# A change to a kernel

A Trainium2 kernel in raw Bass. Each change is traced through the code before it is run; then its result is given, and at the end why.

## The inputs

From the reference program:

~~~python
kernel_name = 'mk_lm_tower_d1_tok_ids256_r4_24edc1'
~~~

The reference program's inputs, by name, type and shape:

~~~text
x: int32 [64, 128]
fside_BS_t: float32 [64, 128]
L0_tok_weight: float32 [64, 256]
L0_attn_Wq: float32 [64, 512]
L0_attn_Wk: float32 [64, 512]
L0_attn_Wv: float32 [64, 512]
L0_attn_Wo: float32 [512, 64]
L0_ffn_router_w1: float32 [64, 32]
L0_ffn_router_b1: float32 [32]
L0_ffn_router_w2: float32 [32, 6]
L0_ffn_router_b2: float32 [6]
L0_ffn_expert_w1: float32 [6, 64, 64]
L0_ffn_expert_b1: float32 [6, 64]
L0_ffn_expert_w2: float32 [6, 64, 64]
L0_ffn_expert_b2: float32 [6, 64]
L0_ffn_expert_w3: float32 [6, 64, 64]
L0_ffn_expert_b3: float32 [6, 64]
~~~

## The kernel

This version passes the check below. Parts that the changes do not touch are left out, as marked.

~~~python
from contextlib import ExitStack
import concourse.bass as bass
from concourse import mybir
F32 = mybir.dt.float32
F32R = mybir.dt.float32r
BF16 = mybir.dt.bfloat16
I32 = mybir.dt.int32
ALU = mybir.AluOpType
ACT = mybir.ActivationFunctionType
AX = mybir.AxisListType
P = 128
D = 64
HEADS = 8
NV = 256
VK = NV // P
NB = 64
S = 128
E = 6
PAIRS = E // 2
EPS = 1e-5
SCALE = float(D) ** 0.5
CG = 8
NG = NV // CG
FB = 16
NF = D // FB
UG = 8
UNITS = NF * NG // UG
UPF = NG // UG
GS_RING, G2_RING, BD_RING = 3, 4, 3
UH = UG // 2
NC = 16
BH = NB // 2
BEHIND = 5
FIRST = 16
PARTS = ((0, 0, NB), (1, 0, NB), (2, 0, FIRST), (2, FIRST, NB))
HEAD_ORDER = (0, 2, 4, 6, 1, 3, 5, 7)
T_BANKS = (2, 3, 4, 0)
BANK_ORDER = (0, 2, 1, 3)
QT = 4
TB = 8
STEPS = NB // TB
TOK = TB * S
HT = TOK // 2
RT = 15
LAG = 1
Z = 3
GROWS = 2 * Z * Z * E
RING = 4
H_RING = 5
C_ID, C_IOTA, C_MASK, C_SEL, C_BM, C_TIE, C_CA, C_CB, C_END = (
    0, 128, 130, 138, 156, 161, 197, 197 + NC, 197 + 2 * NC)
A_BITS, B_BITS = 0x33, 0xCC
def home(r, m):
    return 4 * (m // 2) + 2 * r + m % 2
def build(nc, x_flat, x_t, consts, tab, wk, wqt, wvt, wo, rw1, rb1, rw2, rb2,
          w1, b1, w2, b2, w3, b3, out):
    vo_dram = nc.dram_tensor("vo_scratch", (NV, HEADS, D), F32, kind="Internal").ap()
    parts_dram = nc.dram_tensor("parts_scratch", (RING, Z * E, TOK), BF16, kind="Internal").ap()
    gate_dram = nc.dram_tensor("gate_scratch", (RING, E, TOK), F32, kind="Internal").ap()
    ids_dram = nc.dram_tensor("ids_scratch", (1, NB * S), BF16, kind="Internal").ap()
    with ExitStack() as ctx:
        def sem(name):
            return ctx.enter_context(nc.semaphore(name))
        def sb(name, shape, dt=F32, where=ctx):
            return where.enter_context(nc.sbuf_tensor(name, shape, dt))
        PS = ctx.enter_context(nc.psum_tensor("PS", [P, 8, 512], F32))
        cst = sb("cst", [P, C_END])
        ident = cst[:, C_ID:C_ID + P]
# ... lines 69 to 77 left out
        b1_s, nb2_s = sb("b1_s", [P, 2, PAIRS]), sb("nb2_s", [P, PAIRS])
        W2s = sb("W2s", [P, PAIRS, 2, D])
        W3s = sb("W3s", [P, PAIRS, D])
        BB = sb("BB", [GROWS, 2, D], BF16)
# ... lines 82 to 84 left out
        A = sb("A", [P, NG // 2, NV], F32, att)
        VOr = sb("VOr", [P, NG // 2, D], F32, att)
        BD = [sb(f"BD{i}", [P, UH, QT, FB], F32, att) for i in range(BD_RING)]
# ... lines 88 to 108 left out
        WVO = sb("WVO", [P, HEADS, D], F32, setup)
        VOs = sb("VOs", [P, VK, HEADS * D], F32, setup)
        kT = sb("kT", [P, 4, NV], F32, setup)
        TS = sb("TS", [P, NG, CG, HEADS], F32, setup)
# ... lines 113 to 118 left out
        OH = [sb(f"OH{i}", [P, VK, TOK], BF16) for i in range(2)]
# ... lines 120 to 123 left out
        nrm = sb("nrm", [P, TB // 2, 2, D])
        st = sb("st", [P, 4, TB])
        X2 = [sb(f"X2{i}", [P, HT]) for i in range(RING)]
        RH = sb("RH", [P, TOK // 4])
# ... lines 128 to 132 left out
        rt = sb("rt", [P, 8, TB])
        GT = [sb(f"GT{i}", [TB * E, P]) for i in range(2)]
        WB = [sb(f"WB{i}", [P, PAIRS, TOK]) for i in range(RING)]
        GR = sb("GR", [TB * E, P])
        GZ = [sb(f"GZ{i}", [TB * E, Z, P], BF16) for i in range(2)]
        GP = [sb(f"GP{i}", [GROWS, HT], BF16) for i in range(RING)]
        H1 = [sb(f"H1{q}", [P, TOK]) for q in range(PAIRS)]
        H2g = [sb(f"H2g{q}", [P, TOK]) for q in range(PAIRS)]
        OT = sb("OT", [P, HT])
        Y = [sb(f"Y{i}", [P, TB, D]) for i in range(2)]
# ... lines 143 to 160 left out
        cut_dve, cut_act, cut_pool = (sem(n) for n in ("cut_dve", "cut_act", "cut_pool"))
        ln_dve, ln_act, ln_pool = sem("ln_dve"), sem("ln_act"), sem("ln_pool")
        x_ps, x_sb, rh_ps, rh_sb = (sem(n) for n in ("x_ps", "x_sb", "rh_ps", "rh_sb"))
        rl_ps, rt_dve, ex_act, gate_ready, gt_ps, gt_sb = (sem(n) for n in (
            "rl_ps", "rt_dve", "ex_act", "gate_ready", "gt_ps", "gt_sb"))
        gate_st = [sem(f"gate_st{i}") for i in range(2)]
        wb_ld = [[sem(f"wb_ld{i}{q}") for q in range(PAIRS)] for i in range(RING)]
        gp_ld = [sem(f"gp_ld{i}") for i in range(RING)]
        parts_ok, parts_st = sem("parts_ok"), [sem(f"parts_st{i}") for i in range(2)]
        lower_done = sem("lower_done")
        over_ps, over_sb = sem("over_ps"), sem("over_sb")
        l1_ps, h1_sb, l2_ps, h2_sb, l3_ps, ot_sb, y_ps, y_sb = (sem(n) for n in (
            "l1_ps", "h1_sb", "l2_ps", "h2_sb", "l3_ps", "ot_sb", "y_ps", "y_sb"))
        y_st = [sem(f"y_st{i}") for i in range(2)]
        B_G, B_LG, B_O, B_OT = 0, 4, 4, 6
        B_H, B_X, B_L1, B_L2, B_Y = 0, 1, 3, 5, 7
        C_RL = TOK // 4
        def x_load(eng, i):
            eng.dma_start(xb[i % 2][:], ids_dram[:, i * TOK:(i + 1) * TOK].broadcast_to([P, TOK]))\
               .then_inc(x_ld[i % 2], 16)
# ... lines 181 to 194 left out
        def bank_sent(eng, n, m):
            eng.wait_ge(sent[n % GS_RING][m], 16 * (n // GS_RING + 1))
        def wb_count(s, q):
            return 32 * (s // RING + 1 - (s % RING == 0 and q == 0))
        def part_of(tab, i):
            return tab[:, :, i * TB:(i + 1) * TB, :].rearrange("p k b f -> p k (b f)")
        def upper(ap):
            return ap.bitcast(BF16).rearrange("p k b (f two) -> p k b f two", two=2)[:, :, :, :, 1]
        def last_of(ap, i):
            return ap[:, :, i * TB:(i + 1) * TB, (NF - 1) * FB:]
        def two_banks(b):
            return PS[:, b:b + 2, :].rearrange("p b n -> p (b n)")
        def l2_bank(q):
            return B_X if q == 2 else B_L2
        def place(n):
            return (4 * ((n - BEHIND) // 4), (n - BEHIND) % 4) if n >= BEHIND else (0, -1)
        def part_of_table(ap, p, k):
            q, b0, b1 = PARTS[p]
            return ap[:, k, b0:b1, q * FB:(q + 1) * FB]
        def o_bank(m):
            return B_O + m % 2 if m < 4 * NF - 2 else B_G + m % 2
        def over(ap, n):
            return ap.unsqueeze(2).broadcast_to([ap.shape[0], ap.shape[1], n])
        def head_pair(ap, b):
            h = HEAD_ORDER[2 * b]
            return ap[:, :, :, h:h + 3:2].rearrange("p g c h -> p h g c")
        block = ctx.enter_context(nc.Block())
        @block.sync
        def _(sp):
# ... lines 224 to 251 left out
            x_load(sp, 2)
            sp.wait_ge(oh_b, VK * 2)
            x_load(sp, 3)
            for i in range(STEPS + LAG):
                if i < STEPS:
                    if i + 4 < STEPS:
                        sp.wait_ge(oh_b, VK * (i + 3))
                        x_load(sp, i + 4)
                    sp.wait_ge(gt_sb, i + 1)
                    if i >= RING:
                        for q in range(PAIRS):
                            if wb_count(i - RING, q):
                                sp.wait_ge(wb_ld[i % RING][q], wb_count(i - RING, q))
                        sp.wait_ge(gp_ld[i % RING], 32 * (i // RING))
                    sp.dma_start(gate_dram[i % RING].rearrange("e (t k) -> (e t) k", k=S),
                                 GT[i % 2][:]).then_inc(gate_st[i % 2], 16)
                    sp.wait_ge(parts_ok, 4 * (i + 1))
                    sp.dma_start(parts_dram[i % RING].rearrange("(z e) (t k) -> (e t) z k", z=Z, k=S),
                                 GZ[i % 2][:]).then_inc(parts_st[i % 2], 16)
                    sp.wait_ge(gate_st[i % 2], 16 * (i // 2 + 1))
                    if i >= RING:
                        sp.wait_ge(h2_sb, PAIRS * (i - RING + 1))
                    for q in range(i == 0, PAIRS):
                        for e in range(2):
                            src = gate_dram[i % RING][2 * q + e:2 * q + e + 1].broadcast_to([D, TOK])
                            sp.dma_start(WB[i % RING][e * D:(e + 1) * D, q, :], src).then_inc(wb_ld[i % RING][q], 16)
                    sp.wait_ge(parts_st[i % 2], 16 * (i // 2 + 1))
                    if i >= RING:
                        sp.wait_ge(l3_ps, i - RING + 1)
                    for u in range(2):
                        src = parts_dram[i % RING][:, u * HT:(u + 1) * HT]
                        sp.dma_start(GP[i % RING][u * Z * Z * E:(u + 1) * Z * Z * E, :],
                                     src.unsqueeze(0).broadcast_to([Z, Z * E, HT])).then_inc(gp_ld[i % RING], 16)
                if i >= LAG:
                    s = i - LAG
                    sp.wait_ge(y_sb, s + 1)
                    sp.dma_start(out[s * TB:(s + 1) * TB].rearrange("t p f -> p t f"),
                                 Y[s % 2][:]).then_inc(y_st[s % 2], 16)
            for i in range(2):
                sp.wait_ge(y_st[i], 16 * (STEPS // 2))
        @block.gpsimd
        def _(pool):
# ... lines 294 to 306 left out
            def cut(i):
                pool.tensor_tensor(rem_s[1][:], last_of(Htab[:], i), last_of(upper(Htab[:]), i), ALU.subtract)\
                    .then_inc(cut_pool, 1)
                pool.wait_ge(cut_pool, 3 * i - 2)
                pool.tensor_copy(last_of(Hmid[:], i), rem_s[1][:]).then_inc(cut_pool, 1)
                pool.wait_ge(cut_pool, 3 * i - 1)
                pool.tensor_tensor(last_of(Hlo[:], i), rem_s[1][:], last_of(Hmid[:], i), ALU.subtract)\
                    .then_inc(cut_pool, 1)
            def normalise(i):
                pool.wait_ge(ln_dve, 4 * i + 3)
                pool.wait_ge(cut_pool, 3 * min(i + 1, STEPS - 1))
                if i >= 2:
                    pool.wait_ge(parts_ok, 4 * (i - 1))
                pool.tensor_scalar(st[:, 2, :], st[:, 1, :], EPS, None, ALU.add).then_inc(ln_pool, 1)
                pool.wait_ge(ln_pool, 2 * i + 1)
                pool.tensor_tensor(st[:, 3, :], st[:, 2, :], mhalf[:], ALU.pow).then_inc(ln_pool, 1)
            def gate_parts(i):
                n = 4 * i
                pool.wait_ge(gt_sb, i + 1)
                pool.wait_ge(ln_pool, 2 * min(i + 2, STEPS))
                if i == 0:
                    pool.wait_ge(cut_pool, 9)
                else:
                    pool.wait_ge(parts_ok, n)
                if i >= 2:
                    pool.wait_ge(parts_st[i % 2], 16 * (i // 2))
                g, z = GT[i % 2], GZ[i % 2]
                pool.tensor_copy(z[:, 0], g[:]).then_inc(parts_ok, 1)
                pool.wait_ge(parts_ok, n + 1)
                pool.tensor_tensor(GR[:], g[:], z[:, 0], ALU.subtract).then_inc(parts_ok, 1)
                pool.wait_ge(parts_ok, n + 2)
                pool.tensor_copy(z[:, 1], GR[:]).then_inc(parts_ok, 1)
                pool.wait_ge(parts_ok, n + 3)
                pool.tensor_tensor(z[:, 2], GR[:], z[:, 1], ALU.subtract).then_inc(parts_ok, 1)
            cut(1)
            pool.wait_ge(cut_pool, 3)
            normalise(0)
            pool.wait_ge(ln_pool, 2)
            pool.wait_ge(h_tab, NF * 4 * VK + VK)
            cut(2)
            for i in range(STEPS):
                if i + 1 < STEPS:
                    normalise(i + 1)
                if i == 0:
                    pool.wait_ge(ln_pool, 4)
                    cut(3)
                gate_parts(i)
                if i >= 1 and i + 3 < STEPS:
                    pool.wait_ge(parts_ok, 4 * (i + 1))
                    cut(i + 3)
        @block.scalar
        def _(act):
            act.dma_start(wvt_s[:], wvt.rearrange("(q p) d -> p q d", p=P)).then_inc(ld_v, 16)
# ... lines 360 to 382 left out
            def scores(r):
                act.wait_ge(lg_ps, r + 1)
                act.activation(A[:, r * UH:(r + 1) * UH, :].rearrange("p g a -> p (g a)"),
                               two_banks(B_LG + 2 * (r % 2)), ACT.Sigmoid, scale=SCALE).then_inc(a_ready, 1)
# ... lines 387 to 425 left out
            def relu1(s, q):
                act.wait_ge(l1_ps, PAIRS * s + q + 1)
                if s >= 1:
                    act.wait_ge(l2_ps, PAIRS * (s - 1) + q + 1)
                for u in range(2):
                    ins = act.activation(H1[q][:, u * HT:(u + 1) * HT], PS[:, B_L1 + u, :], ACT.Relu,
                                         bias=b1_s[:, u, q:q + 1])
                ins.then_inc(h1_sb, 1)
            def take_h(i):
                act.wait_ge(h_ps, i + 1)
                if i >= H_RING:
                    act.wait_ge(y_sb, i - H_RING + 1)
                act.activation(H2[i % H_RING][:].rearrange("p t f -> p (t f)"), PS[:, B_H, :], ACT.Copy)\
                   .then_inc(h_sb, 1)
            def squares(i):
                act.wait_ge(ln_dve, 4 * i + 2)
                act.activation(sq[:], xc[:], ACT.Square, scale=1.0 / SCALE).then_inc(ln_act, 1)
            def rows_out(i):
                act.wait_ge(x_ps, i + 1)
                if i >= RING:
                    act.wait_ge(l1_ps, PAIRS * (i - RING + 1))
                act.activation(X2[i % RING][:], PS[:, B_X, :], ACT.Copy).then_inc(x_sb, 1)
            def hidden_out(i):
                act.wait_ge(rh_ps, i + 1)
                if i >= 1:
                    act.wait_ge(rl_ps, i)
                act.activation(RH[:].rearrange("p (u k) -> p u k", u=2), PS[:, B_X:B_X + 2, 0:S], ACT.Relu, bias=rb1_s[:, 0:1]).then_inc(rh_sb, 1)
            def gates_out(i):
                act.wait_ge(gt_ps, i + 1)
                if i >= 2:
                    act.wait_ge(gate_st[i % 2], 16 * (i // 2))
                    act.wait_ge(parts_ok, 4 * (i - 2) + 2)
                act.activation(GT[i % 2][:], PS[0:TB * E, B_H, 0:P], ACT.Copy).then_inc(gt_sb, 1)
# ... lines 459 to 466 left out
            squares(1)
            hidden_out(0)
            relu1(0, 0)
            for i in range(STEPS + LAG):
                a, b, s, ahead = i < STEPS, i >= LAG, i - LAG, i + 1 < STEPS
                if s == 0:
                    relu1(0, 2)
                if s > 0:
                    relu1(s, 1)
                if a:
                    act.wait_ge(rt_dve, RT * i + 4)
                    act.activation(ex[:], ex[:], ACT.Exp).then_inc(ex_act, 1)
                if i + 2 < STEPS:
                    take_h(i + 2)
                if i == 0:
                    relu1(0, 1)
                if a:
                    act.wait_ge(rt_dve, RT * i + 11)
                    act.activation(rt[:, 5, :], rt[:, 4, :], ACT.Exp).then_inc(ex_act, 1)
                if s > 0:
                    relu1(s, 2)
                if a and b:
                    gates_out(i)
                if 1 <= s + 1 < STEPS:
                    relu1(s + 1, 0)
                if ahead:
                    rows_out(i + 1)
                if i == 0:
                    gates_out(0)
                    for u in range(2):
                        act.wait_ge(over_ps, u + 1)
                        act.activation(WB[0][:, 0, u * HT:(u + 1) * HT], PS[:, (B_Y, B_H)[u], :], ACT.Copy)\
                           .then_inc(over_sb, 1)
                    hidden_out(1)
                if i + 2 < STEPS:
                    squares(i + 2)
                if b:
                    act.wait_ge(l3_ps, s + 1)
                    act.activation(OT[:], PS[:, B_Y, :], ACT.Copy).then_inc(ot_sb, 1)
                if b and ahead:
                    hidden_out(i + 1)
        @block.tensor
        def _(pe):
            pe.wait_ge(ld_v, 16)
            pe.wait_ge(ld_o, 16)
# ... lines 512 to 668 left out
            def keep_warm(n):
                any_bits = cst[:].bitcast(BF16)
                for _ in range(n):
                    pe.matmul(PS[:, B_L1, 0:448], any_bits[:, 0:P], any_bits[:, 0:448], start=True, stop=True)
            def gather(i):
                pe.wait_ge(oh_b, VK * (i + 1))
                if i >= 1:
                    pe.wait_ge(cut_pool, 3 * i)
                if i * TB == FIRST:
                    pe.wait_ge(h_tab, NF * 4 * VK + VK)
                if i >= 1:
                    pe.wait_ge(h_sb, i)
                if i >= 3:
                    pe.wait_ge(gt_sb, i - 2)
                if i == 3:
                    pe.wait_ge(over_sb, 2)
                high = upper(Htab[:])[:, :, i * TB:(i + 1) * TB].rearrange("p k b f -> p k (b f)")
                parts = (high, part_of(Hmid, i), part_of(Hlo, i))
                for t in range(TB):
                    for k in range(VK):
                        for x, part in enumerate(parts):
                            ins = pe.matmul(PS[:, B_H, t * D:(t + 1) * D], OH[i % 2][:, k, t * S:(t + 1) * S],
                                            part[:, k, t * D:(t + 1) * D], start=(k == 0 and x == 0),
                                            stop=(k == 1 and x == 2))
                ins.then_inc(h_ps, 1)
# ... lines 694 to 708 left out
                ins.then_inc(h_ps, 1)
            def turn_rows(i):
                pe.wait_ge(ln_dve, 4 * i + 4)
                if i > LAG:
                    pe.wait_ge(h2_sb, PAIRS * (i - LAG))
                for j in range(TB // 2):
                    ins = pe.transpose(PS[:, B_X, j * P:(j + 1) * P], nrm[:, j].rearrange("p u d -> p (u d)"), ident)
                ins.then_inc(x_ps, 1)
            def hidden(i):
                pe.wait_ge(x_sb, i + 1)
                if i == 0:
                    pe.wait_ge(ld_r, 64)
                if i >= 1:
                    pe.wait_ge(rh_sb, i)
                    pe.wait_ge(rt_dve, RT * (i - 1) + 1)
                for j in range(4):
                    for u in range(2):
                        rows = slice(u * D, (u + 1) * D)
                        ins = pe.matmul(PS[32 * j:32 * j + 32, B_X + u, 0:S], R1[rows, :],
                                        X2[i % RING][rows, j * S:(j + 1) * S],
                                        start=True, stop=True, skip_group_check=True)
                ins.then_inc(rh_ps, 1)
            def router(i):
                pe.wait_ge(rh_sb, i + 1)
                for c in range(2):
                    ins = pe.matmul(PS[:, B_X + 1, C_RL + c * 4 * E:C_RL + (c + 1) * 4 * E], RH[:, c * P:(c + 1) * P], R2[:],
                                    start=True, stop=True)
                ins.then_inc(rl_ps, 1)
            def turn_gates(i):
                pe.wait_ge(gate_ready, i + 1)
                if i >= 1:
                    pe.wait_ge(gt_sb, i)
                pe.wait_ge(h_sb, min(i + 3, STEPS))
                pe.transpose(PS[0:D, B_H, 0:P], gate[:], ident).then_inc(gt_ps, 1)
            def gates_over(u):
                if u == 1:
                    pe.wait_ge(gt_sb, 1)
                for j in range(4):
                    for e in range(2):
                        ins = pe.matmul(PS[e * D:(e + 1) * D, (B_Y, B_H)[u], j * P:(j + 1) * P],
                                        gate[:, e * TB + 4 * u + j:e * TB + 4 * u + j + 1].broadcast_to([P, D]), ident,
                                        start=True, stop=True, skip_group_check=True)
                ins.then_inc(over_ps, 1)
            def layer1(s, q):
                if PAIRS * s + q >= 1:
                    pe.wait_ge(h1_sb, PAIRS * s + q)
                if s == 0 and q == 0:
                    pe.wait_ge(ld_w1, 16)
                for u, e in ((0, 0), (1, 1), (0, 1), (1, 0)):
                    rows = slice(u * D, (u + 1) * D)
                    ins = pe.matmul(PS[e * D:(e + 1) * D, B_L1 + u, :], W1s[rows, q * P + e * D:q * P + (e + 1) * D],
                                    X2[s % RING][rows, :], start=True, stop=True, skip_group_check=True)
                ins.then_inc(l1_ps, 1)
            def layer2(s, q):
                pe.wait_ge(h1_sb, PAIRS * s + q + 1)
                if s == 0 and q == 0:
                    pe.wait_ge(ld_w2, 32)
                if q == 2:
                    pe.wait_ge(rh_sb, min(s + LAG + 1, STEPS))
                    pe.wait_ge(rt_dve, RT * min(s + LAG, STEPS - 1) + 1)
                elif PAIRS * s + q >= 1:
                    pe.wait_ge(h2_sb, PAIRS * s + q)
                for u, e in ((0, 0), (0, 1), (1, 1), (1, 0)):
                    rows = slice((u ^ e) * D, (u ^ e) * D + D)
                    ins = pe.matmul(PS[e * D:(e + 1) * D, l2_bank(q) + u, :], W2s[rows, q, e, :],
                                    H1[q][rows, u * HT:(u + 1) * HT], start=True, stop=True, skip_group_check=True)
                ins.then_inc(l2_ps, 1)
            def layer3(s, q):
                pe.wait_ge(h2_sb, PAIRS * s + q + 1)
                if q == 0:
                    if s >= 1:
                        pe.wait_ge(y_sb, s)
                for u in range(2):
                    ins = pe.matmul(PS[u * D:(u + 1) * D, B_Y, :], W3s[:, q, :], H2g[q][:, u * HT:(u + 1) * HT],
                                    start=(q == 0), stop=False, skip_group_check=True)
                if q == PAIRS - 1:
                    pe.wait_ge(gp_ld[s % RING], 32 * (s // RING + 1))
                    for u in range(2):
                        ins = pe.matmul(PS[u * D:(u + 1) * D, B_Y, :], BB[:, u, :], GP[s % RING][:],
                                        start=False, stop=True, skip_group_check=True)
                    ins.then_inc(l3_ps, 1)
            def turn_out(s):
                pe.wait_ge(ot_sb, s + 1)
                for j in range(4):
                    ins = pe.transpose(PS[:, B_Y, j * P:(j + 1) * P], OT[:, j * P:(j + 1) * P], ident)
                ins.then_inc(y_ps, 1)
            pe.wait_ge(gs_dve, 2 * UNITS)
            keep_warm(1)
# ... lines 797 to 801 left out
            keep_warm(3)
            hidden(0)
            layer1(0, 0)
            for i in range(STEPS + LAG):
                a, b, s, ahead = i < STEPS, i >= LAG, i - LAG, i + 1 < STEPS
                if a:
                    router(i)
                if s > 0:
                    layer2(s, 0)
                if i + 2 < STEPS:
                    gather(i + 2)
                if i == 0:
                    layer1(0, 1)
                    layer2(0, 0)
                    turn_rows(1)
                    turn_gates(0)
                    gates_over(0)
                    gates_over(1)
                    hidden(1)
                    layer1(0, 2)
                    continue
                if s > 0:
                    layer1(s, 2)
                layer2(s, 1)
                layer3(s, 0)
                if a:
                    turn_gates(i)
                layer2(s, 2)
                if s + 1 < STEPS:
                    layer1(s + 1, 0)
                layer3(s, 1)
                if ahead:
                    turn_rows(i + 1)
                layer3(s, 2)
                if ahead:
                    hidden(i + 1)
                if s + 1 < STEPS:
                    layer1(s + 1, 1)
                turn_out(s)
        @block.vector
        def _(dve):
            dve.wait_ge(ld_tab, 16)
# ... lines 844 to 910 left out
                def column(c):
                    return cst[0:GROWS, C_BM + c:C_BM + c + 1]
# ... lines 913 to 979 left out
            def one_hot_ids(i):
                dve.wait_ge(x_ld[i % 2], 16 * (i // 2 + 1))
                if i >= 2:
                    dve.wait_ge(h_ps, i - 1)
                for k in range(VK):
                    dve.tensor_scalar(OH[i % 2][:, k, :], xb[i % 2][:], cst[:, C_IOTA + k:C_IOTA + k + 1], None,
                                      ALU.is_equal).then_inc(oh_b, 1)
# ... lines 987 to 1000 left out
            def cut():
                dve.wait_ge(h_tab, NF * 4 * VK)
                for k in range(VK):
                    dve.tensor_tensor(rem_s[0][:, k], last_of(Htab[:], 0)[:, k], last_of(upper(Htab[:]), 0)[:, k],
                                      ALU.subtract).then_inc(cut_dve, 1)
                for k in range(VK):
                    dve.wait_ge(cut_act, k + 1)
                    dve.tensor_tensor(last_of(Hlo[:], 0)[:, k], rem_s[0][:, k], last_of(Hmid[:], 0)[:, k], ALU.subtract)\
                       .then_inc(cut_dve, 1)
            def centre(i):
                dve.wait_ge(h_sb, i + 1)
                dve.tensor_reduce(st[:, 0, :], H2[i % H_RING][:], AX.X, ALU.add).then_inc(ln_dve, 1)
                dve.wait_ge(ln_dve, 4 * i + 1)
                dve.scalar_tensor_tensor(out=xc[:], in0=over(st[:, 0, :], D), scalar=-1.0 / D,
                                         in1=H2[i % H_RING][:], op0=ALU.mult, op1=ALU.add).then_inc(ln_dve, 1)
            def variance(i):
                dve.wait_ge(ln_act, i + 1)
                dve.tensor_reduce(st[:, 1, :], sq[:], AX.X, ALU.add).then_inc(ln_dve, 1)
            def normalise(i):
                dve.wait_ge(ln_pool, 2 * i + 2)
                if i >= 1:
                    dve.wait_ge(x_ps, i)
                dve.tensor_tensor(nrm[:].rearrange("p j u d -> p u j d"), xc[:].rearrange("p (u j) d -> p u j d", u=2),
                                  over(st[:, 3, :], D).rearrange("p (u j) d -> p u j d", u=2), ALU.mult)\
                   .then_inc(ln_dve, 1)
            def gate2(s, q):
                dve.wait_ge(l2_ps, PAIRS * s + q + 1)
                dve.wait_ge(wb_ld[s % RING][q], wb_count(s, q))
                if s >= 1 and q == 0:
                    dve.wait_ge(l3_ps, s)
                dve.scalar_tensor_tensor(out=H2g[q][:], in0=two_banks(l2_bank(q)), scalar=nb2_s[:, q:q + 1],
                                         in1=WB[s % RING][:, q, :], op0=ALU.max, op1=ALU.mult).then_inc(h2_sb, 1)
            def gate2_first():
                dve.wait_ge(l2_ps, 1)
                for u in range(2):
                    dve.wait_ge(over_sb, u + 1)
                    ins = dve.scalar_tensor_tensor(out=H2g[0][:, u * HT:(u + 1) * HT], in0=PS[:, B_L2 + u, :],
                                                   scalar=nb2_s[:, 0:1], in1=WB[0][:, 0, u * HT:(u + 1) * HT],
                                                   op0=ALU.max, op1=ALU.mult)
                ins.then_inc(h2_sb, 1)
            def count_it(ins):
                ins.then_inc(rt_dve, 1)
            def then(ins, n):
                ins.then_inc(rt_dve, 1)
                dve.wait_ge(rt_dve, n)
            def rank_experts(i):
                n = RT * i
                dve.wait_ge(rl_ps, i + 1)
                then(dve.tensor_tensor(lg[:], PS[:, B_X + 1, C_RL:C_RL + TB * E].rearrange("p (t e) -> p t e", e=E),
                                       rb2_s[:].unsqueeze(1).broadcast_to([P, TB, E]), ALU.add), n + 1)
                count_it(dve.tensor_reduce(rt[:, 0, :], lg[:], AX.X, ALU.max))
                then(dve.tensor_tensor(lead[:], lg[:].unsqueeze(2).broadcast_to([P, TB, E, E]),
                                       lg[:].unsqueeze(3).broadcast_to([P, TB, E, E]), ALU.subtract), n + 3)
                count_it(dve.tensor_tensor(ex[:], lg[:], over(rt[:, 0, :], E), ALU.subtract))
                then(dve.tensor_tensor(beats[:], lead[:],
                                       cst[:, C_TIE:C_TIE + E * E].rearrange("p (e f) -> p e f", f=E).unsqueeze(1)
                                       .broadcast_to([P, TB, E, E]), ALU.is_ge), n + 5)
                count_it(dve.tensor_reduce(rank[:], beats[:], AX.X, ALU.add))
            def two_best(i):
                n = RT * i
                dve.wait_ge(ex_act, 2 * i + 1)
                dve.wait_ge(rt_dve, n + 6)
                count_it(dve.scalar_tensor_tensor(out=second[:], in0=rank[:], scalar=1.0, in1=ex[:],
                                                  op0=ALU.is_equal, op1=ALU.mult))
                then(dve.tensor_reduce(rt[:, 1, :], ex[:], AX.X, ALU.add), n + 8)
                count_it(dve.tensor_reduce(rt[:, 3, :], second[:], AX.X, ALU.add))
                then(dve.reciprocal(rt[:, 2, :], rt[:, 1, :]), n + 10)
                count_it(dve.scalar_tensor_tensor(out=rt[:, 4, :], in0=rt[:, 3, :], scalar=-1.0, in1=rt[:, 2, :],
                                                  op0=ALU.add, op1=ALU.mult))
            def gates(i):
                n = RT * i
                dve.wait_ge(ex_act, 2 * i + 2)
                count_it(dve.scalar_tensor_tensor(out=g1[:], in0=rank[:], scalar=1.0, in1=over(rt[:, 5, :], E),
                                                  op0=ALU.is_equal, op1=ALU.mult))
                then(dve.tensor_scalar(rt[:, 6, :], rt[:, 5, :], 1.0, None, ALU.add), n + 13)
                count_it(dve.reciprocal(rt[:, 7, :], rt[:, 6, :]))
                then(dve.scalar_tensor_tensor(out=both[:], in0=rank[:], scalar=0.0, in1=g1[:],
                                              op0=ALU.is_equal, op1=ALU.add), n + 15)
                if i >= 1:
                    dve.wait_ge(gt_ps, i)
                dve.tensor_tensor(gate[:, 0:TB * E].rearrange("p (e t) -> p t e", t=TB), both[:], over(rt[:, 7, :], E),
                                  ALU.mult).then_inc(gate_ready, 1)
            def result(s):
                dve.wait_ge(y_ps, s + 1)
                if s >= 2:
                    dve.wait_ge(y_st[s % 2], 16 * (s // 2))
                dve.tensor_tensor(Y[s % 2][:].rearrange("p (u j) o -> p u j o", u=2),
                                  PS[:, B_Y, :].rearrange("p (j u o) -> p u j o", u=2, o=D),
                                  H2[s % H_RING][:].rearrange("p (u j) o -> p u j o", u=2), ALU.add).then_inc(y_sb, 1)
            cut()
            dve.memset(gate[:, TB * E:D], 0.0)
# ... lines 1092 to 1097 left out
            normalise(0)
            centre(1)
            variance(1)
            for i in range(STEPS + LAG):
                a, b, s, ahead = i < STEPS, i >= LAG, i - LAG, i + 1 < STEPS
                if a:
                    rank_experts(i)
                if s == 0:
                    variance(2)
                if s > 0:
                    gate2(s, 0)
                if a:
                    two_best(i)
                if s >= 1:
                    result(s - 1)
                if not b:
                    normalise(i + 1)
                if a:
                    gates(i)
                if i == 0:
                    centre(2)
                    gate2_first()
                    one_hot_ids(3)
                    continue
                gate2(s, 1)
                if ahead:
                    normalise(i + 1)
                gate2(s, 2)
                if i + 2 < STEPS:
                    centre(i + 2)
                if i + 3 < STEPS:
                    one_hot_ids(i + 3)
                if i + 2 < STEPS:
                    variance(i + 2)
            result(STEPS - 1)
_NAMES = ("x_flat", "x_t", "consts", "tab", "wk", "wqt", "wvt", "wo", "rw1", "rb1", "rw2", "rb2",
          "w1", "b1", "w2", "b2", "w3", "b3")
def shape_constants():
    import numpy as np
    c = np.zeros((P, C_END), np.float32)
    p = np.arange(P)
    c[:, C_ID:C_ID + P] = np.eye(P)
    for k in range(VK):
        c[:, C_IOTA + k] = p + k * P
    c[p, C_MASK + (p // HEADS) % QT] = 1
    for u in range(2):
        for z in range(Z):
            rows = slice((u * Z + z) * Z * E, (u * Z + z + 1) * Z * E)
            c[rows, C_BM + z] = 1
            c[rows, C_BM + Z + u] = 1
    for e in range(E):
        c[(e % 2) * D:(e % 2 + 1) * D, C_SEL + (e // 2) * E + e] = 1
        for f in range(E):
            c[:, C_TIE + e * E + f] = 0.0 if f < e else 1.2e-38 if f > e else 3e38
    for k in range(VK):
        for r in range(2):
            for m in range(QT):
                for i in range(4 * QT):
                    at, token = home(r, m) + 8 * i, k * P + (r * UG + 2 * (i // QT) + m // 2) * CG + m % 2 * QT + i % QT
                    c[:, C_CA + at // 8] = token & A_BITS
                    c[:, C_CB + at % 8 * VK + k] = token & B_BITS
    return c
def kernel(x, fside_BS_t, L0_tok_weight, L0_attn_Wq, L0_attn_Wk, L0_attn_Wv, L0_attn_Wo,
# ... lines 1161 to 1170 left out
    b3_rows = np.tile(np.asarray(L0_ffn_expert_b3), (2 * Z * Z, 1))
# ... lines 1172 to 1177 left out
    arrays = {
# ... lines 1179 to 1187 left out
        "rw1": np.tile(np.asarray(L0_ffn_router_w1), (2, 1)),
        "rb1": np.tile(np.asarray(L0_ffn_router_b1), 4).reshape(P, 1),
# ... lines 1190 to 1200 left out
    for name in _NAMES:
        arrays[name] = np.ascontiguousarray(arrays[name])
        args.append(nc.dram_tensor(name, arrays[name].shape, mybir.dt.from_np(arrays[name].dtype),
                                   kind="ExternalInput").ap())
    out = nc.dram_tensor("h_out", (NB, S, D), F32, kind="ExternalOutput").ap()
    build(nc, *args, out)
    result = run_bass_kernel_spmd(nc, [arrays], core_ids=[0])
    return result.results[0]["h_out"]
~~~

## The check

Each version is built for the chip and then run in the instruction-level simulator with its race detector on. The run must end, and the outputs must be finite and agree with the reference within bounds. A version can fail by a data race, a semaphore race, a deadlock, NaN or inf, wrong values, a read of memory that it has not written, or a refusal by the build. The simulator fills memory that was never written with NaN and refuses most reads of bytes that still belong to an earlier tile.

## Change 1, to the kernel above

~~~diff
--- before.py
+++ after.py
@@ -46,7 +46,7 @@
 Z = 3
 GROWS = 2 * Z * Z * E
 RING = 4
-H_RING = 5
+H_RING = 6
 C_ID, C_IOTA, C_MASK, C_SEL, C_BM, C_TIE, C_CA, C_CB, C_END = (
     0, 128, 130, 138, 156, 161, 197, 197 + NC, 197 + 2 * NC)
 A_BITS, B_BITS = 0x33, 0xCC
@@ -204,8 +204,6 @@
             return ap[:, :, i * TB:(i + 1) * TB, (NF - 1) * FB:]
         def two_banks(b):
             return PS[:, b:b + 2, :].rearrange("p b n -> p (b n)")
-        def l2_bank(q):
-            return B_X if q == 2 else B_L2
         def place(n):
             return (4 * ((n - BEHIND) // 4), (n - BEHIND) % 4) if n >= BEHIND else (0, -1)
         def part_of_table(ap, p, k):
@@ -252,7 +250,12 @@
             x_load(sp, 2)
             sp.wait_ge(oh_b, VK * 2)
             x_load(sp, 3)
+            def result_out(s):
+                sp.wait_ge(y_sb, s + 1)
+                sp.dma_start(out[s * TB:(s + 1) * TB].rearrange("t p f -> p t f"), Y[s % 2][:]).then_inc(y_st[s % 2], 16)
             for i in range(STEPS + LAG):
+                if i >= 3:
+                    result_out(i - 3)
                 if i < STEPS:
                     if i + 4 < STEPS:
                         sp.wait_ge(oh_b, VK * (i + 3))
@@ -262,12 +265,8 @@
                         for q in range(PAIRS):
                             if wb_count(i - RING, q):
                                 sp.wait_ge(wb_ld[i % RING][q], wb_count(i - RING, q))
-                        sp.wait_ge(gp_ld[i % RING], 32 * (i // RING))
                     sp.dma_start(gate_dram[i % RING].rearrange("e (t k) -> (e t) k", k=S),
                                  GT[i % 2][:]).then_inc(gate_st[i % 2], 16)
-                    sp.wait_ge(parts_ok, 4 * (i + 1))
-                    sp.dma_start(parts_dram[i % RING].rearrange("(z e) (t k) -> (e t) z k", z=Z, k=S),
-                                 GZ[i % 2][:]).then_inc(parts_st[i % 2], 16)
                     sp.wait_ge(gate_st[i % 2], 16 * (i // 2 + 1))
                     if i >= RING:
                         sp.wait_ge(h2_sb, PAIRS * (i - RING + 1))
@@ -275,18 +274,20 @@
                         for e in range(2):
                             src = gate_dram[i % RING][2 * q + e:2 * q + e + 1].broadcast_to([D, TOK])
                             sp.dma_start(WB[i % RING][e * D:(e + 1) * D, q, :], src).then_inc(wb_ld[i % RING][q], 16)
+                    sp.wait_ge(parts_ok, 4 * (i + 1))
+                    if i >= RING:
+                        sp.wait_ge(gp_ld[i % RING], 32 * (i // RING))
+                    sp.dma_start(parts_dram[i % RING].rearrange("(z e) (t k) -> (e t) z k", z=Z, k=S),
+                                 GZ[i % 2][:]).then_inc(parts_st[i % 2], 16)
                     sp.wait_ge(parts_st[i % 2], 16 * (i // 2 + 1))
                     if i >= RING:
-                        sp.wait_ge(l3_ps, i - RING + 1)
+                        sp.wait_ge(l3_ps, PAIRS * (i - RING + 1))
                     for u in range(2):
                         src = parts_dram[i % RING][:, u * HT:(u + 1) * HT]
                         sp.dma_start(GP[i % RING][u * Z * Z * E:(u + 1) * Z * Z * E, :],
                                      src.unsqueeze(0).broadcast_to([Z, Z * E, HT])).then_inc(gp_ld[i % RING], 16)
-                if i >= LAG:
-                    s = i - LAG
-                    sp.wait_ge(y_sb, s + 1)
-                    sp.dma_start(out[s * TB:(s + 1) * TB].rearrange("t p f -> p t f"),
-                                 Y[s % 2][:]).then_inc(y_st[s % 2], 16)
+            for s in range(STEPS - 2, STEPS):
+                result_out(s)
             for i in range(2):
                 sp.wait_ge(y_st[i], 16 * (STEPS // 2))
         @block.gpsimd
@@ -314,9 +315,10 @@
                     .then_inc(cut_pool, 1)
             def normalise(i):
                 pool.wait_ge(ln_dve, 4 * i + 3)
-                pool.wait_ge(cut_pool, 3 * min(i + 1, STEPS - 1))
                 if i >= 2:
                     pool.wait_ge(parts_ok, 4 * (i - 1))
+                else:
+                    pool.wait_ge(cut_pool, 3 * (i + 1))
                 pool.tensor_scalar(st[:, 2, :], st[:, 1, :], EPS, None, ALU.add).then_inc(ln_pool, 1)
                 pool.wait_ge(ln_pool, 2 * i + 1)
                 pool.tensor_tensor(st[:, 3, :], st[:, 2, :], mhalf[:], ALU.pow).then_inc(ln_pool, 1)
@@ -324,6 +326,7 @@
                 n = 4 * i
                 pool.wait_ge(gt_sb, i + 1)
                 pool.wait_ge(ln_pool, 2 * min(i + 2, STEPS))
+                pool.wait_ge(cut_pool, 3 * min(i + 3, STEPS - 1))
                 if i == 0:
                     pool.wait_ge(cut_pool, 9)
                 else:
@@ -344,16 +347,16 @@
             pool.wait_ge(ln_pool, 2)
             pool.wait_ge(h_tab, NF * 4 * VK + VK)
             cut(2)
+            normalise(1)
+            pool.wait_ge(ln_pool, 4)
+            cut(3)
             for i in range(STEPS):
-                if i + 1 < STEPS:
-                    normalise(i + 1)
-                if i == 0:
-                    pool.wait_ge(ln_pool, 4)
-                    cut(3)
                 gate_parts(i)
-                if i >= 1 and i + 3 < STEPS:
-                    pool.wait_ge(parts_ok, 4 * (i + 1))
-                    cut(i + 3)
+                if i + 2 < STEPS:
+                    normalise(i + 2)
+                if i + 4 < STEPS:
+                    pool.wait_ge(ln_pool, 2 * (i + 3))
+                    cut(i + 4)
         @block.scalar
         def _(act):
             act.dma_start(wvt_s[:], wvt.rearrange("(q p) d -> p q d", p=P)).then_inc(ld_v, 16)
@@ -444,7 +447,7 @@
                 act.wait_ge(x_ps, i + 1)
                 if i >= RING:
                     act.wait_ge(l1_ps, PAIRS * (i - RING + 1))
-                act.activation(X2[i % RING][:], PS[:, B_X, :], ACT.Copy).then_inc(x_sb, 1)
+                act.activation(X2[i % RING][:], PS[:, B_X + 1, :], ACT.Copy).then_inc(x_sb, 1)
             def hidden_out(i):
                 act.wait_ge(rh_ps, i + 1)
                 if i >= 1:
@@ -467,44 +470,57 @@
             squares(1)
             hidden_out(0)
             relu1(0, 0)
-            for i in range(STEPS + LAG):
-                a, b, s, ahead = i < STEPS, i >= LAG, i - LAG, i + 1 < STEPS
-                if s == 0:
-                    relu1(0, 2)
-                if s > 0:
-                    relu1(s, 1)
-                if a:
-                    act.wait_ge(rt_dve, RT * i + 4)
+            def weights(i, x):
+                act.wait_ge(rt_dve, RT * i + (4, 11)[x])
+                if x == 0:
                     act.activation(ex[:], ex[:], ACT.Exp).then_inc(ex_act, 1)
+                else:
+                    act.activation(rt[:, 5, :], rt[:, 4, :], ACT.Exp).then_inc(ex_act, 1)
+            def layers_out(s):
+                act.wait_ge(l3_ps, PAIRS * (s + 1))
+                act.activation(OT[:], PS[:, B_Y, :], ACT.Copy).then_inc(ot_sb, 1)
+            weights(0, 0)
+            take_h(2)
+            relu1(0, 1)
+            weights(0, 1)
+            rows_out(1)
+            gates_out(0)
+            for u in range(2):
+                act.wait_ge(over_ps, u + 1)
+                act.activation(WB[0][:, 0, u * HT:(u + 1) * HT], PS[:, (B_Y, B_H)[u], :], ACT.Copy).then_inc(over_sb, 1)
+            hidden_out(1)
+            squares(2)
+            relu1(0, 2)
+            weights(1, 0)
+            take_h(3)
+            weights(1, 1)
+            gates_out(1)
+            rows_out(2)
+            relu1(1, 0)
+            hidden_out(2)
+            squares(3)
+            for i in range(2, STEPS + LAG):
+                s = i - LAG
+                if i < STEPS:
+                    weights(i, 0)
                 if i + 2 < STEPS:
                     take_h(i + 2)
-                if i == 0:
-                    relu1(0, 1)
-                if a:
-                    act.wait_ge(rt_dve, RT * i + 11)
-                    act.activation(rt[:, 5, :], rt[:, 4, :], ACT.Exp).then_inc(ex_act, 1)
-                if s > 0:
-                    relu1(s, 2)
-                if a and b:
+                if i + 1 < STEPS:
+                    rows_out(i + 1)
+                if i < STEPS:
+                    weights(i, 1)
+                relu1(s, 1)
+                layers_out(s - 1)
+                if i < STEPS:
                     gates_out(i)
-                if 1 <= s + 1 < STEPS:
-                    relu1(s + 1, 0)
-                if ahead:
-                    rows_out(i + 1)
-                if i == 0:
-                    gates_out(0)
-                    for u in range(2):
-                        act.wait_ge(over_ps, u + 1)
-                        act.activation(WB[0][:, 0, u * HT:(u + 1) * HT], PS[:, (B_Y, B_H)[u], :], ACT.Copy)\
-                           .then_inc(over_sb, 1)
-                    hidden_out(1)
                 if i + 2 < STEPS:
                     squares(i + 2)
-                if b:
-                    act.wait_ge(l3_ps, s + 1)
-                    act.activation(OT[:], PS[:, B_Y, :], ACT.Copy).then_inc(ot_sb, 1)
-                if b and ahead:
+                relu1(s, 2)
+                if i + 1 < STEPS:
                     hidden_out(i + 1)
+                if s + 1 < STEPS:
+                    relu1(s + 1, 0)
+            layers_out(STEPS - 1)
         @block.tensor
         def _(pe):
             pe.wait_ge(ld_v, 16)
@@ -709,18 +725,18 @@
                 ins.then_inc(h_ps, 1)
             def turn_rows(i):
                 pe.wait_ge(ln_dve, 4 * i + 4)
-                if i > LAG:
-                    pe.wait_ge(h2_sb, PAIRS * (i - LAG))
+                if i >= 1:
+                    pe.wait_ge(rh_sb, i)
+                    pe.wait_ge(rt_dve, RT * (i - 1) + 1)
                 for j in range(TB // 2):
-                    ins = pe.transpose(PS[:, B_X, j * P:(j + 1) * P], nrm[:, j].rearrange("p u d -> p (u d)"), ident)
+                    ins = pe.transpose(PS[:, B_X + 1, j * P:(j + 1) * P], nrm[:, j].rearrange("p u d -> p (u d)"), ident)
                 ins.then_inc(x_ps, 1)
             def hidden(i):
                 pe.wait_ge(x_sb, i + 1)
                 if i == 0:
                     pe.wait_ge(ld_r, 64)
-                if i >= 1:
-                    pe.wait_ge(rh_sb, i)
-                    pe.wait_ge(rt_dve, RT * (i - 1) + 1)
+                if i >= 4:
+                    pe.wait_ge(y_sb, i - 3)
                 for j in range(4):
                     for u in range(2):
                         rows = slice(u * D, (u + 1) * D)
@@ -763,21 +779,17 @@
                 pe.wait_ge(h1_sb, PAIRS * s + q + 1)
                 if s == 0 and q == 0:
                     pe.wait_ge(ld_w2, 32)
-                if q == 2:
-                    pe.wait_ge(rh_sb, min(s + LAG + 1, STEPS))
-                    pe.wait_ge(rt_dve, RT * min(s + LAG, STEPS - 1) + 1)
-                elif PAIRS * s + q >= 1:
+                if PAIRS * s + q >= 1:
                     pe.wait_ge(h2_sb, PAIRS * s + q)
                 for u, e in ((0, 0), (0, 1), (1, 1), (1, 0)):
                     rows = slice((u ^ e) * D, (u ^ e) * D + D)
-                    ins = pe.matmul(PS[e * D:(e + 1) * D, l2_bank(q) + u, :], W2s[rows, q, e, :],
+                    ins = pe.matmul(PS[e * D:(e + 1) * D, B_L2 + u, :], W2s[rows, q, e, :],
                                     H1[q][rows, u * HT:(u + 1) * HT], start=True, stop=True, skip_group_check=True)
                 ins.then_inc(l2_ps, 1)
             def layer3(s, q):
                 pe.wait_ge(h2_sb, PAIRS * s + q + 1)
-                if q == 0:
-                    if s >= 1:
-                        pe.wait_ge(y_sb, s)
+                if q == 0 and s >= 1:
+                    pe.wait_ge(ot_sb, s)
                 for u in range(2):
                     ins = pe.matmul(PS[u * D:(u + 1) * D, B_Y, :], W3s[:, q, :], H2g[q][:, u * HT:(u + 1) * HT],
                                     start=(q == 0), stop=False, skip_group_check=True)
@@ -786,11 +798,14 @@
                     for u in range(2):
                         ins = pe.matmul(PS[u * D:(u + 1) * D, B_Y, :], BB[:, u, :], GP[s % RING][:],
                                         start=False, stop=True, skip_group_check=True)
-                    ins.then_inc(l3_ps, 1)
+                ins.then_inc(l3_ps, 1)
             def turn_out(s):
                 pe.wait_ge(ot_sb, s + 1)
+                pe.wait_ge(rh_sb, min(s + 4, STEPS))
+                if s >= 1:
+                    pe.wait_ge(y_sb, s)
                 for j in range(4):
-                    ins = pe.transpose(PS[:, B_Y, j * P:(j + 1) * P], OT[:, j * P:(j + 1) * P], ident)
+                    ins = pe.transpose(PS[:, B_X, j * P:(j + 1) * P], OT[:, j * P:(j + 1) * P], ident)
                 ins.then_inc(y_ps, 1)
             pe.wait_ge(gs_dve, 2 * UNITS)
             keep_warm(1)
@@ -802,42 +817,56 @@
             keep_warm(3)
             hidden(0)
             layer1(0, 0)
-            for i in range(STEPS + LAG):
-                a, b, s, ahead = i < STEPS, i >= LAG, i - LAG, i + 1 < STEPS
-                if a:
+            router(0)
+            gather(2)
+            layer1(0, 1)
+            layer2(0, 0)
+            turn_rows(1)
+            turn_gates(0)
+            gates_over(0)
+            gates_over(1)
+            hidden(1)
+            layer1(0, 2)
+            router(1)
+            gather(3)
+            layer2(0, 1)
+            turn_gates(1)
+            layer3(0, 0)
+            layer2(0, 2)
+            turn_rows(2)
+            layer1(1, 0)
+            hidden(2)
+            for i in range(2, STEPS + LAG):
+                s = i - LAG
+                if i >= 3:
+                    turn_out(i - 3)
+                if i == 2:
+                    gather(4)
+                if i < STEPS:
                     router(i)
-                if s > 0:
-                    layer2(s, 0)
-                if i + 2 < STEPS:
+                if 2 < i < STEPS - 2:
                     gather(i + 2)
-                if i == 0:
-                    layer1(0, 1)
-                    layer2(0, 0)
-                    turn_rows(1)
-                    turn_gates(0)
-                    gates_over(0)
-                    gates_over(1)
-                    hidden(1)
-                    layer1(0, 2)
-                    continue
-                if s > 0:
-                    layer1(s, 2)
+                if i + 1 < STEPS:
+                    turn_rows(i + 1)
+                layer2(s, 0)
+                layer1(s, 1)
+                layer3(s - 1, 1)
+                layer3(s - 1, 2)
+                if i < STEPS:
+                    turn_gates(i)
                 layer2(s, 1)
+                layer1(s, 2)
+                if i + 1 < STEPS:
+                    hidden(i + 1)
                 layer3(s, 0)
-                if a:
-                    turn_gates(i)
+                if i == STEPS + LAG - 1:
+                    turn_out(s - 1)
                 layer2(s, 2)
                 if s + 1 < STEPS:
                     layer1(s + 1, 0)
-                layer3(s, 1)
-                if ahead:
-                    turn_rows(i + 1)
-                layer3(s, 2)
-                if ahead:
-                    hidden(i + 1)
-                if s + 1 < STEPS:
-                    layer1(s + 1, 1)
-                turn_out(s)
+            layer3(STEPS - 1, 1)
+            layer3(STEPS - 1, 2)
+            turn_out(STEPS - 1)
         @block.vector
         def _(dve):
             dve.wait_ge(ld_tab, 16)
@@ -1026,9 +1055,9 @@
             def gate2(s, q):
                 dve.wait_ge(l2_ps, PAIRS * s + q + 1)
                 dve.wait_ge(wb_ld[s % RING][q], wb_count(s, q))
-                if s >= 1 and q == 0:
-                    dve.wait_ge(l3_ps, s)
-                dve.scalar_tensor_tensor(out=H2g[q][:], in0=two_banks(l2_bank(q)), scalar=nb2_s[:, q:q + 1],
+                if s >= 1:
+                    dve.wait_ge(l3_ps, PAIRS * (s - 1) + q + 1)
+                dve.scalar_tensor_tensor(out=H2g[q][:], in0=two_banks(B_L2), scalar=nb2_s[:, q:q + 1],
                                          in1=WB[s % RING][:, q, :], op0=ALU.max, op1=ALU.mult).then_inc(h2_sb, 1)
             def gate2_first():
                 dve.wait_ge(l2_ps, 1)
@@ -1085,7 +1114,7 @@
                 if s >= 2:
                     dve.wait_ge(y_st[s % 2], 16 * (s // 2))
                 dve.tensor_tensor(Y[s % 2][:].rearrange("p (u j) o -> p u j o", u=2),
-                                  PS[:, B_Y, :].rearrange("p (j u o) -> p u j o", u=2, o=D),
+                                  PS[:, B_X, :].rearrange("p (j u o) -> p u j o", u=2, o=D),
                                   H2[s % H_RING][:].rearrange("p (u j) o -> p u j o", u=2), ALU.add).then_inc(y_sb, 1)
             cut()
             dve.memset(gate[:, TB * E:D], 0.0)
@@ -1098,38 +1127,47 @@
             normalise(0)
             centre(1)
             variance(1)
-            for i in range(STEPS + LAG):
-                a, b, s, ahead = i < STEPS, i >= LAG, i - LAG, i + 1 < STEPS
-                if a:
+            rank_experts(0)
+            two_best(0)
+            normalise(1)
+            gates(0)
+            centre(2)
+            gate2_first()
+            one_hot_ids(3)
+            rank_experts(1)
+            variance(2)
+            two_best(1)
+            gates(1)
+            gate2(0, 1)
+            normalise(2)
+            gate2(0, 2)
+            centre(3)
+            one_hot_ids(4)
+            variance(3)
+            normalise(3)
+            for i in range(2, STEPS + LAG):
+                s = i - LAG
+                if i < STEPS:
                     rank_experts(i)
-                if s == 0:
-                    variance(2)
-                if s > 0:
-                    gate2(s, 0)
-                if a:
+                if s >= 2:
+                    result(s - 2)
+                if i < STEPS:
                     two_best(i)
-                if s >= 1:
-                    result(s - 1)
-                if not b:
-                    normalise(i + 1)
-                if a:
+                gate2(s, 0)
+                if i < STEPS:
                     gates(i)
-                if i == 0:
-                    centre(2)
-                    gate2_first()
-                    one_hot_ids(3)
-                    continue
+                if i + 2 < STEPS:
+                    centre(i + 2)
                 gate2(s, 1)
-                if ahead:
-                    normalise(i + 1)
+                if i + 2 < STEPS:
+                    variance(i + 2)
+                if i + 3 < STEPS:
+                    one_hot_ids(i + 3)
                 gate2(s, 2)
                 if i + 2 < STEPS:
-                    centre(i + 2)
-                if i + 3 < STEPS:
-                    one_hot_ids(i + 3)
-                if i + 2 < STEPS:
-                    variance(i + 2)
-            result(STEPS - 1)
+                    normalise(i + 2)
+            for s in range(STEPS - 2, STEPS):
+                result(s)
 _NAMES = ("x_flat", "x_t", "consts", "tab", "wk", "wqt", "wvt", "wo", "rw1", "rb1", "rw2", "rb2",
           "w1", "b1", "w2", "b2", "w3", "b3")
 def shape_constants():
~~~

### Trace

1. The hunks in order.
- `H_RING` goes from 5 to 6, one more H2 slot. `l2_bank` is deleted.
- sync: the output store becomes `result_out(i - 3)` at the loop top. The `parts_dram` store and its `parts_ok` and `gp_ld` waits move after the WB loads. The `l3_ps` wait becomes `PAIRS * (i - RING + 1)`.
- gpsimd: `normalise(1)` and `cut(3)` are hoisted; the loop becomes gate_parts(i), normalise(i+2), cut(i+4); the `cut_pool` waits change.
- scalar: `rows_out` reads bank 2; the order is rewritten with an unrolled head.
- tensor: `turn_rows` writes bank 2, `turn_out` writes bank 1, `layer2` always uses banks 5 and 6, `l3_ps` counts every layer3, and the order is rewritten.
- vector: `gate2` waits and bank, `result` reads bank 1, new order.

2. Constants: STEPS=8, PAIRS=3, RING=4, TOK=1024, HT=512. Banks: H=0, X=1 and 2, L1=3 and 4, L2=5 and 6, Y=7. Router logits lie in bank 2, columns 256 to 303.

3. Does each index still run once? turn_out: i=3..8 gives 0..5, then `turn_out(s - 1)` at i=8 gives 6, and the tail gives 7. result: i=3..8 gives 0..5, the tail 6 and 7; `result_out` matches. Gathers 2 and 3 are in the head, 4 at i=2, and `2 < i < STEPS - 2` gives 5, 6, 7. Cuts are 1, 2, 3, then 4..7. One-hots 3 and 4 are in the head, then 5, 6, 7. turn_rows and hidden cover 1, 2, then 3..7. layer3 goes (0,0), then (s-1,1), (s-1,2), (s,0), ending with (7,1), (7,2). All complete and in order.

4. Bank 2: can turn_rows(i+1) overwrite live hidden values or logits? It now writes all 512 columns. It waits `rh_sb` i+1 (hidden_out(i) has read) and `rt_dve` 15i+1 (the logits add has read). hidden(i+1) follows, waiting `x_sb` i+2, so rows_out(i+1) has read. router(i+1) waits `rh_sb` i+2. The waits taken from hidden now sit in turn_rows, earlier on the same queue; the Trainium skill's PSUM page says matmuls complete in program order. Closed.

5. Bank 1: is it shared safely by hidden and turn_out? At i=5, turn_out(2) waits `rh_sb` 6, so hidden_out(5) has finished, and `y_sb` 2, so result(1) has finished. hidden(6) waits `y_sb` 3, so result(2) has read. At i=2, hidden(3) follows no turn_out. At the end, turn_out(5) waits `rh_sb` min(9,8)=8; turn_out(6) waits `y_sb` 6; turn_out(7) waits `y_sb` 7. Between two turn_outs either a hidden or the `y_sb` wait orders the reader. No collision remains.

6. Bank 7 and OT. layer3(s,0) opens with start and waits `ot_sb` s, so layers_out(s-1) has read. No other group enters bank 7 between (s,0) and (s,2), so the written bits stay. The early gates_over(0) copy is covered, since layer3(0,0) waits `h2_sb` 1 and gate2_first waits `over_sb` 2. OT has one buffer: layers_out(s) waits `l3_ps` 3(s+1), whose last layer3 stands after turn_out(s-1) on the tensor queue, in the middle (turn_out(2) at the top of i=5, layer3(3,2) later) and at the end (turn_out(6) before (7,2)). Ordered.

7. H2g and L2. gate2(s,q) waits `l3_ps` 3(s-1)+q+1, exactly layer3(s-1,q). layer2(s,q) waits `h2_sb` 3s+q, the previous gate2, before refilling banks 5 and 6. relu1(s,q) waits `l2_ps` 3(s-1)+q+1 for H1. The sync wait `l3_ps` 3(i-3) names layer3(i-4,2), the last reader of GP[i%4]. Every printed `l3_ps` user was rescaled.

8. Bank 0. gather(3) waits `gt_sb` 1 and `over_sb` 2; turn_gates(1) waits `h_sb` 4, i.e. take_h(3). gather(4) waits `h_sb` 4 and `gt_sb` 2. At i=5, gather(7) waits `h_sb` 7 and `gt_sb` 5; turn_gates(5) waits `h_sb` 8. Consistent. The gate tile: gates(1) waits only `gt_ps` 1, but gates_over reads it later; gate2_first's `over_sb` 2 wait precedes gates(1) on the vector queue.

9. Does the head deadlock? The sequence is:
- turn_rows(1) needs `ln_dve` 8, from normalise(1), which needs `ln_pool` 4 from the hoisted pool call.
- gates(0) needs `ex_act` 2, after take_h(2) and relu1(0,1), both already fed.
- router(1) needs hidden_out(1), after the over copies.
- weights(1,1) follows take_h(3), from gather(3), needing cut 3 (`cut_pool` 9), done before the pool loop.
- normalise(2) needs `ln_pool` 6: gate_parts(0) then pool normalise(2), after variance(2), after squares(2), which follows hidden_out(1).
- turn_rows(2) needs `ln_dve` 12; then rows_out(2) and hidden(2).
- squares(3) needs centre(3), which follows gate2(0,2), whose layer2(0,2) precedes turn_rows(2). normalise(3) needs pool trip 1, with `cut_pool` 12 from trip 0.
No cycle.

10. A middle trip, i=4, s=3. turn_out(1) needs `ot_sb` 2 (trip 3). router(4), gather(6): one-hot 6 was made at trip 3, cut 6 at pool trip 2. turn_rows(5) needs normalise(5), at vector trip 3. layer1(3,1) feeds relu1(3,1); layer3(2,2) feeds layers_out(2). turn_gates(4) needs gates(4), behind gate2(3,0), whose WB came in sync trip 3. hidden(5) needs `y_sb` 2, result(1), near the top of vector trip 4. centre(6) needs take_h(6), which waits `y_sb` 1. squares(6) follows gates_out(4), feeds variance(6), then pool normalise(6) after gate_parts(4). Progress holds.

11. The last trip, i=8: layers_out(6) waits `l3_ps` 21, issued before layer3(7,0), which waits `ot_sb` 7. turn_out(6) precedes layer2(7,2); result(6) is after the vector loop but needs only `y_ps` 7 and `y_st[0]` 48, and turn_out(7) needs `y_sb` 7. It ends.

12. Can sync starve others? At i=3 `result_out(0)` waits `y_sb` 1, made at vector trip 3 from data of sync trips 0 to 2. x_load(7) is then needed at vector trip 4. Output stores of one parity do not overlap: result(s) waits `y_st` 16(s//2) first. The final 64 per parity is met. `gate_dram` reuse still waits `wb_ld`; `parts_dram` reuse keeps its `gp_ld` wait, only later.

13. Layer-norm scratch and pool. centre(4) follows normalise(3) on the vector queue. squares(j) waits `ln_dve` 4j+2, past variance(j-1). Pool's write of `st[:, 3]` waits `ln_dve` 4j+3, past normalise(j-1). `rem_s[1]`: gate_parts(i) waits `cut_pool` 3·min(i+3,7), so cut(i+4) starts after cut(i+3) finished. normalise(1) waits `cut_pool` 6 before cut(3).

14. H2 slots: take_h(6) waits result(0), take_h(7) result(1). The extra slot should be 2 KiB; its allocation line and the total are left out. The opening lines for gather, token_hots and the attention banks are partly left out too. turn_rows(0) in bank 2 comes after normalise(0), which needs the finished tables, and hidden(0) already used that bank.

15. Weighing: no fault was found. The riskiest new access is turn_out into bank 1 between hidden_out and the next hidden; `pe.wait_ge(rh_sb, min(s + 4, STEPS))` and hidden's `pe.wait_ge(y_sb, i - 3)` close it. What remains is unseen space and unseen head lines. The forecast is a pass.

Verdict before the run: it passes the check (chance of passing: 89 in 100).

### Result

The version passed the check. It also gave the right result on a Trainium2 chip.

## Why change 1 passed

A near version deadlocked:

~~~text
DeadlockException: Deadlock detected!
simulate(): machine quiescent with 9 timeline(s) still parked — deadlock:
  Core 0: PL waits for an instruction of its own.
  Core 0: PL is stuck at I-453 (EventSemaphore, just before kernel.py:321): cut_pool (Sem175) is 12 and must be >= 15. PL I-458 (TensorTensor, kernel.py:309) would add 1, but comes 3 instructions after this wait, on the same engine; 8 more instructions would add to it.
  Core 0: ACT is stuck at I-824 (Activation, kernel.py:475): rt_dve (Sem184) is 30 and must be >= 34. DVE I-3474 (TensorTensor, kernel.py:1077) would add 1, but comes 2 instructions after I-3471, where DVE is stuck; 89 more instructions would add to it.
[cut]
~~~

From that version to this one:

~~~diff
--- before.py
+++ after.py
@@ -316,7 +316,8 @@
             def normalise(i):
                 pool.wait_ge(ln_dve, 4 * i + 3)
-                pool.wait_ge(cut_pool, 3 * min(i + 1 + (i >= 3), STEPS - 1))
                 if i >= 2:
-                    pool.wait_ge(parts_ok, 4 * (i - 1 - (i == 2)))
+                    pool.wait_ge(parts_ok, 4 * (i - 1))
+                else:
+                    pool.wait_ge(cut_pool, 3 * (i + 1))
                 pool.tensor_scalar(st[:, 2, :], st[:, 1, :], EPS, None, ALU.add).then_inc(ln_pool, 1)
                 pool.wait_ge(ln_pool, 2 * i + 1)
~~~

The narrow place is the `cut_pool` wait ahead of Pool's layer-norm work. In the new loop, trip 1 runs `gate_parts(1)`, `normalise(3)` and then `cut(5)`. Before `normalise(3)`, the counter can hold only what cuts 1 to 4 add, 12.

The near version waited on `3 * min(i + 1 + (i >= 3), STEPS - 1)`, which is 15 for i=3. The message shows that: `cut_pool` is 12 and must be >= 15, and PL I-458, which would add, comes after the wait on the same engine. I-458 is likely the first subtraction of `cut(5)`: with the 8 other instructions it makes 9, the increments of cuts 5 to 7. ACT, waiting for `rt_dve` 34, that is `weights(2, 0)`, is likely downstream.

The passing code keeps `cut_pool` only for i=0 and 1, as `3 * (i + 1)`: 3 and 6, from cuts already issued. Later it waits `parts_ok` for `4 * (i - 1)`, the total after `gate_parts(i - 2)`, just issued: 8 for i=3. Cut order stays in `gate_parts`, through `3 * min(i + 3, STEPS - 1)`: 9 at trip 0, 12 at trip 1, both already issued.

The rule, from code and message, is that an engine cannot wait for an increment it issues later.

The trace in hindsight. The forecast was right. Step 9 decided it, by following Pool through trip 1 "with `cut_pool` 12 from trip 0"; step 13 supported it by checking the `gate_parts` count. Neither worked out the `parts_ok` wait that `normalise` keeps for i >= 2, where its `cut_pool` wait is dropped: 4 for i=2 and 8 for i=3, both met by the `gate_parts` call just before. Step 14 rested on the left-out H2 allocation and opening lines; the result settles that the version builds, ends and gives right values, in the simulator and on the chip.

To carry over. When a loop on one engine is reordered, compute every wait on that engine's own counter against the increments issued before it, at the first call where the formula changes, here `normalise(3)`, in trip 1.
